# A change to a kernel

A Trainium2 kernel in raw Bass. Each change is traced through the code before it is run; then its result is given, and at the end why.

## The inputs

From the reference program:

~~~python
kernel_name = 'mk_gnn_preln_d2_gnn_r8_9c01ce'
~~~

The reference program's inputs, by name, type and shape:

~~~text
x: float32 [12500, 128]
src: int32 [212500]
dst: int32 [212500]
edge_attr_128: float32 [212500, 128]
edge_type_8: int32 [212500]
L0_gnn_W1: float32 [128, 128]
L0_gnn_b1: float32 [128]
L0_gnn_W2: float32 [128, 128]
L0_gnn_b2: float32 [128]
L1_gnn_basis1: float32 [4, 128, 128]
L1_gnn_comp1: float32 [8, 4]
L1_gnn_root1: float32 [128, 128]
L1_gnn_bias1: float32 [128]
L1_gnn_basis2: float32 [4, 128, 128]
L1_gnn_comp2: float32 [8, 4]
L1_gnn_root2: float32 [128, 128]
L1_gnn_bias2: float32 [128]
~~~

## The kernel

This version passes the check below. Parts that the changes do not touch are left out, as marked.

~~~python
from contextlib import ExitStack, contextmanager
import numpy as np
import concourse.bass as bass
from concourse import mybir
ALU = mybir.AluOpType
ACT = mybir.ActivationFunctionType
F32 = mybir.dt.float32
BF16 = mybir.dt.bfloat16
I32 = mybir.dt.int32
AX_X = mybir.AxisListType.X
P = 128
F = 128
# ... lines 13 to 67 left out
class Graph:
    def __init__(self, nc, ctx, N, E):
        self.N, self.E = N, E
        self.NBLK = -(-N // P)
        self.NBX = self.NBLK + 1
        self.NG = -(-(-(-E // GE)) // (2 * UNROLL)) * (2 * UNROLL)
        self.NT = self.NG * TG
        self.QP = self.NG // 4
        self.EQ = 4 * GE
        self.ELAST = E - (self.NG - 1) * GE
        self.NROWS = self.NBLK * P
        self.TRASH = self.NROWS
        assert 0 < self.ELAST <= GE and self.ELAST % TG == 0 and self.QP <= P
# ... lines 81 to 105 left out
        NBX, NT, NG = self.NBX, self.NT, self.NG
        self.xs = sb("xs", [P, NBX, F])
# ... lines 108 to 197 left out
def add_window(nc, dve, g, sums, window, s_pass, s_sum, entry, number, start=0):
# ... lines 199 to 201 left out
    for mask, at in ((g.mask_hi, b), (g.mask_lo, b + 1)):
        to = sums[:, bass.ds(at, 1), :].rearrange("p a r -> p (a r)")
        nc.vector.scalar_tensor_tensor(to, window, mask[:, bass.ds(entry, 1)], to, ALU.mult, ALU.add).then_inc(s_sum, 1)
# ... lines 205 to 215 left out
def prepare(nc, g, so, x, src, dst, edge_type, W1, b1, W2, b2, basis, comp, root, bias):
    N, E, NG, NBLK, NBX, QP, EQ = g.N, g.E, g.NG, g.NBLK, g.NBX, g.QP, g.EQ
    CB = 3
# ... lines 219 to 223 left out
    PART = NCH // 3
    WIDE = (QP - 1) // 32 * 32
    PIECES = 3 if WIDE else 2
    bounds = [0, PART * CB, 2 * PART * CB, NBX]
# ... lines 228 to 233 left out
    with ExitStack() as ctx:
# ... lines 235 to 238 left out
        wide = [sb(f"ids{k}", [P, EQ], I32) for k in range(3)]
        ids = [wide[k][0:QP, :] for k in range(3)]
        idf = [ids[k].bitcast(F32) for k in range(3)]
        spare = sb("spare", [P, max(EQ, g.NT)], I32)
        idt = spare[0:QP, 0:EQ]
        parts = sb("parts", [QP, 2, EQ], BF16)
        span = sb("span", [QP, 2, 4])
# ... lines 246 to 250 left out
        off_i = sb("off_i", [P, NG], I32)
        widest = sb("widest", [P, 1])
        fits = sb("fits", [P, 2])
        done_i = sb("done_i", [P, NG], I32)
        done_f = done_i[:, :].bitcast(F32)
        part_i = sb("part_i", [P, 1], I32)
        iota_i = sb("iota_i", [P, R], I32)
        pow2_i = sb("pow2_i", [P, 1], I32)
        dst_i = spare[:, 0:g.NT]
        scaled = sb("scaled", [F, F])
        digits = [wide[1][:, 0:EQ // 2].bitcast(BF16)[:, k * NTA:(k + 1) * NTA] for k in range(2)]
        pick = wide[1][:, EQ // 2:].bitcast(F32)
        one_hi = [wide[0][:, :].bitcast(BF16)[:, k * SLAB * DIG:(k + 1) * SLAB * DIG] for k in range(2)]
        one_lo = [spare[:, :].bitcast(BF16)[:, k * SLAB * LOW:(k + 1) * SLAB * LOW] for k in range(2)]
        bin_i = sb("bin_i", [P, P], I32)
        part_j = sb("part_j", [P, 2], I32)
        part_f = sb("part_f", [P, 2])
        bin_hi = sb("bin_hi", [P, P])
        bin_lo = sb("bin_lo", [P, P])
        agree = sb("agree", [P, DIG // 2 * LOW])
        agree_hi = sb("agree_hi", [P, P])
        before = sb("before", [P, P])
        upto = sb("upto", [P, P])
        by_bin = sb("by_bin", [P, DIG // 2 * LOW])
        sums8 = sb("sums8", [P, LOW])
        hist = sb("hist", [P, 1])
        end = sb("end", [P, 1])
        room = spare[:, SLAB * LOW:]
        ended = room[:, 0:NMAIN // 2].bitcast(BF16)
        fix_i = [room[:, NMAIN // 2 + k * P:NMAIN // 2 + k * P + NFIX] for k in range(2)]
        fix_f = room[:, NMAIN // 2 + 2 * P:NMAIN // 2 + 2 * P + NFIX].bitcast(F32)
        hist_b = room[:, NMAIN // 2 + 3 * P:NMAIN // 2 + 4 * P].bitcast(F32)
        assert SLAB * LOW + NMAIN // 2 + 4 * P <= EQ
        two_p = sb("two_p", [P, 1])
        neglog = sb("neglog", [P, P])
        b2b = sb("b2b", [P, F])
        bsum = sb("bsum", [P, F])
        bpart = [sb(f"bpart{k}", [P, F], BF16) for k in range(3)]
        basis_sb = [sb(f"basis_sb{k}", [F, NBASIS, F]) for k in range(2)]
        comp_sb = [sb(f"comp_sb{k}", [P, R * NBASIS]) for k in range(2)]
        bn = sb("bn", [P, NBX, 6])
        bn_tmp = sb("bn_tmp", [P, NBX])
        h = [sb(f"h{k}", [P, CB, F]) for k in range(NH)]
        rest = [sb(f"rest{k}", [P, CB, F]) for k in range(NR)]
        split = [sb(f"split{k}", [P, CB, 3, F], BF16) for k in range(NSP)]
        s_binned = sem("p_binned")
        s_counted = sem("p_counted")
        s_pads = sem("p_pads")
        s_x = [sem(f"p_x{k}") for k in range(3)]
        s_ids = [sem(f"p_ids{k}") for k in range(3)]
        s_idf = sem("p_idf")
        s_col_tr = sem("p_col_tr")
        s_col = sem("p_col")
        s_wrel = sem("p_wrel")
        s_weights = sem("p_weights")
        s_iota = sem("p_iota")
        s_chain = sem("p_chain")
        s_parts = sem("p_parts")
        s_rows = sem("p_rows")
        s_last = sem("p_last")
        s_span = sem("p_span")
        s_span_out = sem("p_span_out")
        s_span_in = sem("p_span_in")
        s_neglog = sem("p_neglog")
        s_bsum = sem("p_bsum")
        s_bn = sem("p_bn")
        s_norm = sem("p_norm")
        s_std = sem("p_std")
        s_h = sem("p_h")
        s_part1 = sem("p_part1")
        s_rest1 = sem("p_rest1")
        s_part2 = sem("p_part2")
        s_part3 = sem("p_part3")
        s_split_out = [sem(f"p_split_out{k}") for k in range(NSP)]
        x_rest = N - (NBLK - 1) * P
        x_main = x[0:(NBLK - 1) * P, :].rearrange("(b p) f -> p b f", p=P)
        ids_in = (dst, src, edge_type)
        block = ctx.enter_context(nc.Block())
        @block.sync
        def _(sp):
# ... lines 331 to 342 stand in the diff
                sp.dma_start(g.split_dram[c * CB * P:(c + 1) * CB * P, :].rearrange("(b p) f -> p b f", p=P),
                             split[k][:, :, :, :].rearrange("p b k f -> p b (k f)")).then_inc(s_split_out[k], 16)
            def store_rows():
                sp.wait_ge(s_parts, 1)
                for half in range(2):
                    for s in range(4):
                        sp.dma_start(g.rows_dram[:, half, :].rearrange("(q s) e -> q s e", s=4)[:, s, :],
                                     parts[:, half, s * GE:(s + 1) * GE]).then_inc(s_rows, 16)
            sp.wait_ge(s_ids[1], 16 * PIECES)
            sp.dma_start(g.last_dram.rearrange("(a e) -> a e", a=1), ids[1][QP - 1:QP, EQ - GE:EQ]).then_inc(s_last, 16)
            sp.wait_ge(s_span, 2)
            for k in range(2):
                sp.dma_start(g.span_dram[k, :].rearrange("(q s) -> q s", s=4), span[:, k, :]).then_inc(s_span_out, 16)
            sp.wait_ge(s_span_out, 32)
            sp.dma_start(span_b[:, :, :], g.span_dram.partition_broadcast(P)).then_inc(s_span_in, 16)
            for c in range(PART):
                store(c)
            store_rows()
            for c in range(PART, NCH):
                store(c)
            sp.wait_ge(s_rows, 8 * 16)
            for k in range(NSP):
                sp.wait_ge(s_split_out[k], 16 * len(range(k, NCH, NSP)))
        @block.gpsimd
        def _(pool):
            nc.gpsimd.memset(g.ident[:, :], 0.0).then_inc(s_iota, 1)
            pool.wait_ge(s_iota, 1)
            nc.gpsimd.affine_select(out=g.ident[:, :], in_=g.ident[:, :], compare_op=ALU.not_equal, fill=1.0,
                                    base=0, pattern=[[-1, P]], channel_multiplier=1).then_inc(s_iota, 1)
            nc.gpsimd.iota(part_i[:, :], [[0, 1]], base=0, channel_multiplier=1).then_inc(s_iota, 1)
            nc.gpsimd.iota(iota_i[:, :], [[1, R]], base=0, channel_multiplier=0).then_inc(s_iota, 1)
            nc.gpsimd.iota(first_i[:, :], [[P, NG]], base=0, channel_multiplier=0).then_inc(s_iota, 1)
            nc.gpsimd.iota(done_i[:, :], [[1, NG // 4], [0, 4]], base=1 - SETTLE // 4, channel_multiplier=0).then_inc(s_iota, 1)
            nc.gpsimd.iota(bin_i[:, :], [[1, P]], base=0, channel_multiplier=0).then_inc(s_iota, 1)
            nc.gpsimd.iota(so.unit_row[:, 0:NMAIN], [[UNIT, NMAIN]], base=0, channel_multiplier=0).then_inc(s_iota, 1)
            pool.wait_ge(s_weights, 16 * 12)
            chain = Chain(pool, s_wrel)
            for k in range(2):
                for r in range(R):
                    w = g.wrel[k][:, r * F:(r + 1) * F]
                    for b in range(NBASIS):
                        c = r * NBASIS + b
                        chain(nc.gpsimd.tensor_scalar(scaled[:, :] if b else w, basis_sb[k][:, b, :], comp_sb[k][:, c:c + 1], None, ALU.mult))
                        if b:
# ... lines 387 to 397 stand in the diff
            act.dma_start(g.b1c[:, :], b1.rearrange("(f a) -> f a", a=1)).then_inc(s_weights, 16)
            for k in range(2):
                act.dma_start(comp_sb[k][:, :], comp[k].rearrange("r b -> (r b)").partition_broadcast(P)).then_inc(s_weights, 16)
                act.dma_start(basis_sb[k][:, :, :], basis[k].rearrange("b i o -> i b o")).then_inc(s_weights, 16)
                act.dma_start(g.wroot[k][:, :], root[k]).then_inc(s_weights, 16)
                act.dma_start(g.biasb[k][:, :], bias[k].partition_broadcast(P)).then_inc(s_weights, 16)
            def columns(turn):
                col = (g.dstcol, g.srccol, g.etcol)[turn]
                for s in range(4):
                    act.wait_ge(s_col_tr, turn * 4 + s + 1)
                    nc.scalar.activation(col[:, :].rearrange("p (q s j) -> p s j q", s=4, j=TG)[:, s],
                                         g.bank[s][:, 0:TG * QP].rearrange("p (j q) -> p j q", j=TG), ACT.Copy).then_inc(s_col, 1)
            def deviation(k):
                rstd = g.rstd[:, bounds[k]:bounds[k + 1]]
                act.wait_ge(s_norm, 2 * k + 1)
                nc.scalar.activation(rstd, rstd, ACT.Sqrt, bias=g.eps[:, 0:1]).then_inc(s_std, 1)
            def second_part(c):
                act.wait_ge(s_rest1, c + 1)
                nc.scalar.activation(split[c % NSP][:, :, 1, :], rest[c % NR][:, :, :], ACT.Copy).then_inc(s_part2, 1)
            def split_chunk(c):
                need(act, s_rest1, c - NH + 1)
                for i in range(c * CB, c * CB + CB):
                    nc.scalar.activation(h[c % NH][:, i - c * CB, :], g.xs[:, i, :], ACT.Relu,
                                         bias=g.shift[:, i:i + 1], scale=g.rstd[:, i:i + 1]).then_inc(s_h, 1)
                act.wait_ge(s_h, c * CB + CB)
                need(act, s_split_out[c % NSP], c // NSP * 16)
                nc.scalar.activation(split[c % NSP][:, :, 0, :], h[c % NH][:, :, :], ACT.Copy).then_inc(s_part1, 1)
# ... lines 425 to 432 stand in the diff
                    split_chunk(c)
                    if c == 2 * PART + 3:
                        columns(2)
                    if k < 2 and c == bounds[k + 1] // CB - 3:
                        deviation(k + 1)
            for c in range(NCH - LAG, NCH):
                second_part(c)
        @block.tensor
        def _(pe):
            pe.wait_ge(s_iota, 8)
            def turn_ids(k):
                pe.wait_ge(s_idf, k + 1)
                for s in range(4):
                    need(pe, s_col, k * 4 + s - 3)
                    for j in range(TG):
                        ins = nc.tensor.transpose(g.bank[s][:, j * QP:(j + 1) * QP],
                                                  idf[k][:, s * GE + j:(s + 1) * GE:TG], g.ident[0:QP, 0:QP])
                    ins.then_inc(s_col_tr, 1)
            turn_ids(0)
            pe.wait_ge(s_neglog, 1)
            pe.wait_ge(s_weights, 16 * 12)
            nc.tensor.matmul(g.bank[4][:, 0:F], neglog[:, :], g.w2[:, :], start=True, stop=True).then_inc(s_bsum, 1)
            turn_ids(1)
            joint, totals, ends = g.bank[5][:, 0:DIG // 2 * LOW], g.bank[5][:, 64:65], g.bank[5][:, 65:66]
            for n, (c0, count) in enumerate(slabs):
                pe.wait_ge(s_binned, n + 1)
                for c in range(0, count, 8):
                    ins = nc.tensor.matmul(joint, one_hi[n % 2][:, c * DIG:(c + 8) * DIG], one_lo[n % 2][:, c * LOW:(c + 8) * LOW],
                                           start=n == 0 and c == 0, stop=n == len(slabs) - 1 and c == count - 8)
                ins.then_inc(s_counted, 1)
            turn_ids(2)
            pe.wait_ge(s_binned, len(slabs) + 1)
            for b in range(LOW):
                ins = nc.tensor.matmul(totals, pick[:, b * P:(b + 1) * P], sums8[:, b:b + 1], start=b == 0, stop=b == LOW - 1)
            ins.then_inc(s_counted, 1)
            pe.wait_ge(s_binned, len(slabs) + 2)
            nc.tensor.matmul(g.bank[6][:, 0:P], hist_b, before[:, :], start=True, stop=True)
            nc.tensor.matmul(ends, upto[:, :], hist[:, :], start=True, stop=True).then_inc(s_counted, 1)
            pe.wait_ge(s_binned, len(slabs) + 3)
            nc.tensor.matmul(g.bank[7][:, 0:NMAIN], g.ones3[:, :], ended, start=True, stop=True).then_inc(s_counted, 1)
        @block.vector
        def _(dve):
            chain = Chain(dve, s_chain)
            v = nc.vector
            v.memset(g.xs[:, NBLK - 1:NBX, :], 0.0).then_inc(s_pads, 1)
            v.memset(ids[0][WIDE:QP, :], PAD_DST).then_inc(s_pads, 1)
            v.memset(ids[1][WIDE:QP, :], g.TRASH).then_inc(s_pads, 1)
            v.memset(ids[2][WIDE:QP, :], R).then_inc(s_pads, 1)
            chain(v.memset(so.zeros[:, :], 0.0))
            chain(v.memset(neglog[:, :], -LOG2))
            chain(v.memset(g.eps[:, :], EPS))
            def to_floats(k):
                if k == 0:
                    dve.wait_ge(s_parts, 1)
                if k == 1:
                    dve.wait_ge(s_last, 16)
                dve.wait_ge(s_ids[k], 16 * PIECES)
                v.tensor_copy(idf[k], ids[k]).then_inc(s_idf, 1)
            def group_spans():
                by_group = [ap.rearrange("q (s e) -> q s e", s=4) for ap in (idf[0], idt.bitcast(F32))]
                dve.wait_ge(s_idf, 1)
                v.tensor_reduce(span[:, 0, :], by_group[0], AX_X, ALU.min).then_inc(s_span, 1)
                chain(v.scalar_tensor_tensor(by_group[1], by_group[0], float(PAD_DST), by_group[0], ALU.is_lt, ALU.mult))
                v.tensor_reduce(span[:, 1, :], by_group[1], AX_X, ALU.max).then_inc(s_span, 1)
            def dst_parts():
                dve.wait_ge(s_ids[0], 16 * PIECES)
                chain(v.tensor_scalar(idt, ids[0], 7, None, ALU.arith_shift_right))
                chain(v.tensor_copy(parts[:, 0, :], idt))
                chain(v.tensor_scalar(idt, ids[0], P - 1, None, ALU.bitwise_and))
                v.tensor_copy(parts[:, 1, :], idt).then_inc(s_parts, 1)
            def moments(k):
                dve.wait_ge(s_x[k], 32 if k == 2 else 16)
                for b in range(bounds[k], bounds[k + 1]):
                    v.bn_stats(bn[:, b, :], g.xs[:, b, :]).then_inc(s_bn, 1)
            def variance(k):
                dve.wait_ge(s_bn, bounds[k + 1])
                norm_stats(nc, chain, g, bn, bn_tmp, slice(bounds[k], bounds[k + 1]))
                v.engine_nop().then_inc(s_norm, 1)
            def scales(k):
                dve.wait_ge(s_std, k + 1)
                norm_scale(nc, chain, g, slice(bounds[k], bounds[k + 1]))
                v.engine_nop().then_inc(s_norm, 1)
            def third_part(c):
                dve.wait_ge(s_part2, c + 1)
                v.tensor_tensor(split[c % NSP][:, :, 2, :], rest[c % NR][:, :, :], split[c % NSP][:, :, 1, :],
                                ALU.subtract).then_inc(s_part3, 1)
            def split_chunks(c0, c1):
                for c in range(c0, c1):
                    need(dve, s_part3, c - NR + 1)
                    dve.wait_ge(s_part1, c + 1)
                    v.tensor_tensor(rest[c % NR][:, :, :], h[c % NH][:, :, :], split[c % NSP][:, :, 0, :],
                                    ALU.subtract).then_inc(s_rest1, 1)
                    if c >= LAG:
                        third_part(c - LAG)
            def constants():
                dve.wait_ge(s_iota, 8)
                chain(v.tensor_copy(g.part[:, :], part_i[:, :]))
                chain(v.tensor_copy(g.iota_c[:, :, :], bin_i[:, :].unsqueeze(2).to_broadcast([P, P, TG])))
                chain(v.tensor_copy(g.iota_r[:, :], iota_i[:, :]))
                chain(v.tensor_copy(first, first_i[:, :]))
                chain(v.tensor_scalar(g.trash_row[:, :], g.part[:, :], float(g.TRASH + 1), None, ALU.add))
            def low_bits():
                dve.wait_ge(s_col, 4)
                chain(v.tensor_copy(dst_i, g.dstcol[:, :]))
                chain(v.tensor_scalar(dst_i, dst_i, P - 1, None, ALU.bitwise_and))
                chain(v.tensor_copy(g.local16[:, :], dst_i))
# ... lines 539 to 570 left out
            def same_partition():
                blk = so.src_blk[:, :].rearrange("p (g j) -> p g j", j=TG)
                to = so.within[:, :].rearrange("p (g j) -> p g j", j=TG)
                chain(v.memset(to[:, :, 0], 0.0))
                for j in range(1, TG):
                    chain(v.tensor_tensor(to[:, :, j], blk[:, :, j], blk[:, :, 0], ALU.is_equal))
                    for k in range(1, j):
                        chain(v.tensor_tensor(off_f[:, 0:g.NA], blk[:, :, j], blk[:, :, k], ALU.is_equal))
                        chain(v.tensor_tensor(to[:, :, j], to[:, :, j], off_f[:, 0:g.NA], ALU.add))
            def count_slabs(n0, n1):
                for n in range(n0, min(n1, len(slabs))):
                    c0, count = slabs[n]
                    need(dve, s_counted, n - 1)
                    for to, size, digit in ((one_hi[n % 2], DIG, digits[0]), (one_lo[n % 2], LOW, digits[1])):
                        ins = v.tensor_tensor(to[:, 0:count * size].rearrange("p (c d) -> p c d", d=size),
                                              g.iota_c[:, 0:size, 0].unsqueeze(1).to_broadcast([P, count, size]),
                                              digit[:, c0:c0 + count].unsqueeze(2).to_broadcast([P, count, size]), ALU.is_equal)
                    ins.then_inc(s_binned, 1)
            def bin_sums():
                dve.wait_ge(s_counted, len(slabs))
                chain(v.tensor_tensor(by_bin[:, :], g.bank[5][:, 0:DIG // 2 * LOW], agree[:, :], ALU.mult))
                chain(v.tensor_reduce(sums8[:, :], by_bin[:, :].rearrange("p (i b) -> p b i", b=LOW), AX_X, ALU.add))
            def histogram():
                dve.wait_ge(s_counted, len(slabs) + 1)
                chain(v.tensor_copy(hist[:, :], g.bank[5][:, 64:65]))
                v.tensor_copy(hist_b, hist[:, :].to_broadcast([P, P])).then_inc(s_binned, 1)
            def unit_ends():
                dve.wait_ge(s_counted, len(slabs) + 2)
                chain(v.tensor_copy(end[:, :], g.bank[5][:, 65:66]))
                v.tensor_scalar(ended, so.unit_row[:, 0:NMAIN], end[:, 0:1], None, ALU.is_ge).then_inc(s_binned, 1)
            def fix_units():
                row, up = fix_i[0], fix_i[1]
                to_row, to_blk, to_off = so.unit_row[:, NMAIN:], so.unit_blk[:, NMAIN:], so.unit_off[:, NMAIN:]
                chain(v.tensor_copy(row, g.bank[6][:, 0:NFIX]))
                chain(v.tensor_scalar(up, row, UNIT - 1, None, ALU.add))
                chain(v.tensor_scalar(up, up, -UNIT, None, ALU.bitwise_and))
                chain(v.tensor_scalar(row, row, -2, None, ALU.bitwise_and))
                chain(v.tensor_scalar(to_row, row, g.NA * GE - UNIT, None, ALU.min))
                chain(v.tensor_tensor(up, up, to_row, ALU.subtract))
                chain(v.tensor_copy(fix_f, up))
                chain(v.tensor_scalar(fix_f, fix_f, two_p[:, 0:1], None, ALU.is_gt))
                chain(v.tensor_scalar(to_off, so.iota_f[:, 0:NFIX], -float(P), BIG, ALU.mult, ALU.add))
                chain(v.tensor_tensor(to_off, to_off, fix_f, ALU.mult))
                chain(v.tensor_scalar(to_off, to_off, -BIG, None, ALU.add))
                chain(v.tensor_scalar(to_blk, bin_i[:, 0:NFIX], NBX - 1, None, ALU.min))
            def main_units():
                dve.wait_ge(s_counted, len(slabs) + 3)
                chain(v.tensor_copy(so.unit_blk[:, 0:NMAIN], g.bank[7][:, 0:NMAIN]))
                chain(v.tensor_scalar(so.unit_off[:, 0:NMAIN], g.bank[7][:, 0:NMAIN], -float(P), None, ALU.mult))
            def duplicates():
                chain(v.tensor_scalar(pow2_i[:, :], g.part[:, :], -float(1 << 23), 190.0 * (1 << 23), ALU.mult, ALU.add))
                chain(v.tensor_copy(g.pow2[:, :].bitcast(I32), pow2_i[:, :]))
                chain(v.tensor_scalar(g.dup_above[:, :], pow2_i[:, :].bitcast(F32), 2.5, None, ALU.mult))
                v.memset(g.cnt[:, :, :], 0.0)
                v.memset(g.zero16[:, :], 0.0)
                v.memset(g.ones3[:, :], 1.0)
                chain(v.memset(g.bias3[:, :], 0.0))
                chain(v.memset(g.coef[0:2, :], 1.0))
                chain(v.memset(g.coef[0:1, :], float(P)))
            def group_bases():
                dve.wait_ge(s_span_in, 16)
                chain(v.tensor_tensor(off_f[:, :], span_b[:, 1, :], span_b[:, 0, :], ALU.subtract))
                chain(v.reduce_max(widest[:, :], off_f[:, :], AX_X))
                chain(v.tensor_scalar(fits[:, 0:1], widest[:, :], float(P), None, ALU.is_lt))
                chain(v.tensor_tensor(g.base_f[:, :], span_b[:, 0, :], first, ALU.subtract))
                chain(v.scalar_tensor_tensor(g.base_f[:, :], g.base_f[:, :], fits[:, 0:1], first, ALU.mult, ALU.add))
                chain(v.tensor_copy(g.base[:, :], g.base_f[:, :]))
            def group_blocks():
                chain(v.tensor_scalar(g.blk[:, :], g.base[:, :], 7, None, ALU.arith_shift_right))
                chain(v.tensor_scalar(off_i[:, :], g.base[:, :], P - 1, None, ALU.bitwise_and))
                chain(v.tensor_copy(blk_f[:, :], g.blk[:, :]))
                chain(v.tensor_copy(off_f[:, :], off_i[:, :]))
                chain(v.tensor_copy(done_f, done_i[:, :]))
                chain(v.tensor_tensor(done_f, done_f, blk_f[:, :], ALU.subtract))
                chain(v.reduce_max(widest[:, :], done_f, AX_X))
            def group_masks():
                chain(v.tensor_scalar(fits[:, 1:2], widest[:, :], 0.0, fits[:, 0:1], ALU.is_le, ALU.mult))
                chain(v.tensor_scalar(g.mask_hi[:, :], off_f[:, :], g.part[:, 0:1], None, ALU.is_le))
                chain(v.tensor_scalar(g.mask_lo[:, :], g.mask_hi[:, :], -1.0, 1.0, ALU.mult, ALU.add))
                chain(v.tensor_scalar(g.neg_nid[:, :], g.base_f[:, :], g.part[:, 0:1], -1.0, ALU.add, ALU.mult))
                chain(v.tensor_scalar(blk_f[:, :], blk_f[:, :], float(P), g.part[:, 0:1], ALU.mult, ALU.add))
                chain(v.scalar_tensor_tensor(g.nid_res[:, :], g.mask_lo[:, :], float(P), blk_f[:, :], ALU.mult, ALU.add))
                chain(v.tensor_copy(g.ctl[:, :], fits[:, :]))
            def wanted():
                chain(v.tensor_scalar(off_f[:, :], g.neg_nid[:, :], -1.0, None, ALU.mult))
                chain(v.tensor_copy(off_i[:, :], off_f[:, :]))
                chain(v.tensor_scalar(off_i[:, :], off_i[:, :], P - 1, None, ALU.bitwise_and))
                chain(v.tensor_copy(g.want[:, :], off_i[:, :]))
            def biases():
                dve.wait_ge(s_bsum, 1)
                chain(v.tensor_tensor(bsum[:, :], g.bank[4][:, 0:F], b2b[:, :], ALU.add))
                for k in range(3):
                    chain(v.tensor_copy(bpart[k][:, :], bsum[:, :]))
                    chain(v.tensor_tensor(bsum[:, :], bsum[:, :], bpart[k][:, :], ALU.subtract))
                    for j in range(TG):
                        chain(v.tensor_copy(g.bias3[32 * k:32 * k + 1, j * F:(j + 1) * F], bpart[k][32 * k:32 * k + 1, :]))
# ... lines 667 to 675 stand in the diff
            chain(v.tensor_scalar(g.neg_b1[:, :], g.b1c[:, :], -1.0, None, ALU.mult))
            split_chunks(0, 2)
            moments(1)
            split_chunks(2, 3)
            variance(1)
            split_chunks(3, 4)
            constants()
            split_chunks(4, 5)
            low_bits()
            split_chunks(5, 6)
            source_blocks()
            split_chunks(6, 8)
            count_slabs(0, 2)
            split_chunks(8, 9)
            bin_constants()
            split_chunks(9, PART)
            scales(1)
            split_chunks(PART, PART + 1)
            count_slabs(2, 4)
            split_chunks(PART + 1, PART + 2)
            moments(2)
            split_chunks(PART + 2, PART + 3)
            variance(2)
            bin_masks()
            split_chunks(PART + 3, PART + 4)
            count_slabs(4, 6)
            split_chunks(PART + 4, PART + 5)
            count_slabs(6, len(slabs))
            split_chunks(PART + 5, PART + 6)
            to_floats(2)
            bin_sums()
            split_chunks(PART + 6, PART + 7)
            bin_picks()
            split_chunks(PART + 7, PART + 8)
            duplicates()
            split_chunks(PART + 8, PART + 9)
            group_bases()
            split_chunks(PART + 9, 2 * PART)
            scales(2)
            split_chunks(2 * PART, 2 * PART + 1)
            histogram()
            split_chunks(2 * PART + 1, 2 * PART + 2)
            group_blocks()
            unit_ends()
            split_chunks(2 * PART + 2, 2 * PART + 4)
            group_masks()
            split_chunks(2 * PART + 4, 2 * PART + 5)
            fix_units()
            split_chunks(2 * PART + 5, 2 * PART + 6)
            wanted()
            main_units()
            split_chunks(2 * PART + 6, 2 * PART + 7)
            same_partition()
            split_chunks(2 * PART + 7, 2 * PART + 9)
            biases()
            split_chunks(2 * PART + 9, NCH)
            for c in range(NCH - LAG, NCH):
                third_part(c)
def filter_layer(nc, g, so, edge_attr, src):
    N, E, NG, NA, NBX = g.N, g.E, g.NG, g.NA, g.NBX
    NE = 4
    NTO = 4
    NU = 4
    HALF = TG // 2
    with ExitStack() as ctx:
        def sb(name, shape, dt=F32):
            return ctx.enter_context(nc.sbuf_tensor(name, shape, dt))
        def sem(name):
            return nc.alloc_semaphore(name)
        edges = [sb(f"edges{k}", [P, TG, F]) for k in range(NE)]
        rows = [sb(f"rows{k}", [2, GE], BF16) for k in range(NE)]
        low = [sb(f"low{k}", [P, GE], BF16) for k in range(NE)]
        src_row = [sb(f"src_row{k}", [P, GE], I32) for k in range(2)]
        unit = [sb(f"unit{k}", [P, UNITS, UNIT // P, F + 1]) for k in range(NU)]
        unit_hot = [sb(f"unit_hot{k}", [P, UNITS, UNIT // P, P]) for k in range(2)]
        place = sb("place", [P, TG])
        win = [sb(f"win{k}", [P, 3 * F], BF16) for k in range(NE)]
        edges_t = [sb(f"edges_t{k}", [F, GE]) for k in range(2)]
        log1p = [sb(f"log1p{k}", [F, GE]) for k in range(2)]
        soft = [sb(f"soft{k}", [F, GE]) for k in range(2)]
# ... lines 756 to 810 left out
        def _(sp):
            def load_edges(s, k):
                need(sp, s_tr, s.at(NE - 1))
                if isinstance(s.i, int) and s.c == NG - 1 and g.ELAST < GE:
                    sp.dma_start(edges[k][0:g.ELAST // TG, :, :],
                                 edge_attr[(NG - 1) * GE:E, :].rearrange("(p j) f -> p j f", j=TG)).then_inc(s_edges[k], 16)
# ... lines 817 to 1059 left out
        def _(dve):
# ... lines 1061 to 1085 left out
            def message(s, to, lag, bank):
                v.tensor_tensor(to[:, :, 0:F], bank[:, :].rearrange("p (j f) -> p j f", j=TG),
# ... lines 1088 to 1120 left out
            def add_unit(b, m):
# ... lines 1122 to 1125 left out
                to = g.xs[:, bass.ds(at, 1), :].rearrange("p a f -> p (a f)")
                need(dve, s_added, b.at(lag) * UNITS + m)
                v.tensor_tensor(to, to, reduced[m], ALU.add).then_inc(s_added, 1)
# ... lines 1129 to 1240 left out
def make_table(nc, g, hacc):
    NBLK = g.NBLK
    HL = 2
    ML = HL + 2
    with ExitStack() as ctx:
# ... lines 1246 to 1270 left out
        s_x = sem("t_x")
# ... lines 1272 to 1289 left out
        def _(act):
            def step(s):
                if s.live(HL, NBLK):
# ... lines 1293 to 1295 left out
                    nc.scalar.activation(h[k][:, :], one(g.xs, s.at(HL)), ACT.Relu, bias=shift[k][:, 0:1],
# ... lines 1297 to 1330 left out
        def _(dve):
# ... lines 1332 to 1337 left out
            def step(s):
# ... lines 1339 to 1346 left out
                if s.live(0, NBLK):
                    need(dve, s_added, s.at(0) + 1)
                    v.tensor_tensor(one(g.xs, s.at(0)), one(g.xs, s.at(0)), added[k0][:, :], ALU.add).then_inc(s_x, 1)
# ... lines 1350 to 1352 left out
                if s.live(0, NBLK):
                    need(dve, s_x, s.at(0) + 1)
                    apart(dve, g.gate)
                    v.bn_stats(bn[k0][:, :], one(g.xs, s.at(0))).then_inc(s_bn, 1)
# ... lines 1357 to 1389 left out
def convolve(nc, g, hacc, which, out):
    NG = g.NG
    sums = hacc if which == 0 else g.xs
# ... lines 1393 to 1397 left out
    NBLK = g.NBLK
    TAIL = max(AHEAD + 4, OUT0 + 4 * (NBLK - 1) + 1 - NG) if weigh else AHEAD + 4
    HALF = R * F // 2
    with ExitStack() as ctx:
# ... lines 1402 to 1496 left out
        else:
            @block.sync
            def _(sp):
                rest = g.N - (NBLK - 1) * P
                def settled():
                    def store(t):
                        need(sp, s_sum, settled_sums(t))
                        sp.dma_start(out[bass.ds(t * P, P), :], one(g.xs, t)).then_inc(s_out, 16)
# ... lines 1505 to 1509 left out
                def finish():
# ... lines 1511 to 1516 left out
                    with sp.Fori(0, NBLK - 1) as t:
                        sp.dma_start(out[bass.ds(t * P, P), :], one(g.xs, t)).then_inc(s_out, 16)
                for_order(sp, g, settled, None, finish)
                need(sp, s_sum, 2 * NG)
                sp.dma_start(out[(NBLK - 1) * P:g.N, :], g.xs[0:rest, NBLK - 1, :]).then_inc(s_out, 16)
# ... lines 1522 to 1645 left out
        def _(dve):
# ... lines 1647 to 1662 left out
            def copy_left(t, k, used):
# ... lines 1664 to 1669 left out
                v.tensor_tensor(one(g.xs, t), one(g.xs, t), own_part[:, :], ALU.add).then_inc(s_nodes, 1)
# ... lines 1671 to 1762 left out
~~~

## The check

Each version is built for the chip and then run in the instruction-level simulator with its race detector on. The run must end, and the outputs must be finite and agree with the reference within bounds. A version can fail by a data race, a semaphore race, a deadlock, NaN or inf, wrong values, a read of memory that it has not written, or a refusal by the build. The simulator fills memory that was never written with NaN and refuses most reads of bytes that still belong to an earlier tile.

## Change 1, to the kernel above

~~~diff
--- before.py
+++ after.py
@@ -331,12 +331,11 @@
             if WIDE:
                 for k, ap in enumerate(ids_in):
                     sp.dma_start(ids[k][0:WIDE, :], ap[0:WIDE * EQ].rearrange("(q e) -> q e", e=EQ)).then_inc(s_ids[k], 16)
-            for k, ap in enumerate(ids_in):
-                sp.wait_ge(s_pads, k + 2)
-                sp.dma_start(ids[k][WIDE:QP - 1, :],
-                             ap[WIDE * EQ:(QP - 1) * EQ].rearrange("(q e) -> q e", e=EQ)).then_inc(s_ids[k], 16)
-                sp.dma_start(ids[k][QP - 1:QP, 0:E - (QP - 1) * EQ],
-                             ap[(QP - 1) * EQ:E].rearrange("(a e) -> a e", a=1)).then_inc(s_ids[k], 16)
+            for k in range(3):
+                to = min(bounds[k + 1], NBLK - 1)
+                sp.dma_start(g.xs[:, bounds[k]:to, :], x_main[:, bounds[k]:to, :]).then_inc(s_x[k], 16)
+            sp.wait_ge(s_pads, 1)
+            sp.dma_start(g.xs[0:x_rest, NBLK - 1, :], x[(NBLK - 1) * P:N, :]).then_inc(s_x[2], 16)
             def store(c):
                 k = c % NSP
                 sp.wait_ge(s_part3, c + 1)
@@ -387,11 +386,12 @@
                             chain(nc.gpsimd.tensor_tensor(w, w, scaled[:, :], ALU.add))
         @block.scalar
         def _(act):
-            for k in range(3):
-                to = min(bounds[k + 1], NBLK - 1)
-                act.dma_start(g.xs[:, bounds[k]:to, :], x_main[:, bounds[k]:to, :]).then_inc(s_x[k], 16)
-            act.wait_ge(s_pads, 1)
-            act.dma_start(g.xs[0:x_rest, NBLK - 1, :], x[(NBLK - 1) * P:N, :]).then_inc(s_x[2], 16)
+            for k, ap in enumerate(ids_in):
+                act.wait_ge(s_pads, k + 2)
+                act.dma_start(ids[k][WIDE:QP - 1, :],
+                             ap[WIDE * EQ:(QP - 1) * EQ].rearrange("(q e) -> q e", e=EQ)).then_inc(s_ids[k], 16)
+                act.dma_start(ids[k][QP - 1:QP, 0:E - (QP - 1) * EQ],
+                             ap[(QP - 1) * EQ:E].rearrange("(a e) -> a e", a=1)).then_inc(s_ids[k], 16)
             act.dma_start(g.w2[:, :], W2).then_inc(s_weights, 16)
             act.dma_start(b2b[:, :], b2.partition_broadcast(P)).then_inc(s_weights, 16)
             act.dma_start(g.w1[:, :], W1).then_inc(s_weights, 16)
@@ -425,8 +425,8 @@
                 if c >= LAG:
                     second_part(c - LAG)
             columns(0)
+            columns(1)
             deviation(0)
-            columns(1)
             for k in range(3):
                 act.wait_ge(s_norm, 2 * k + 2)
                 for c in range(bounds[k] // CB, bounds[k + 1] // CB):
@@ -667,9 +667,9 @@
             dst_parts()
             to_floats(0)
             to_floats(1)
+            group_spans()
             moments(0)
             variance(0)
-            group_spans()
             scales(0)
             dve.wait_ge(s_weights, 16 * 12)
             v.tensor_scalar(neglog[:, :], neglog[:, :], g.b1c[:, 0:1], None, ALU.add).then_inc(s_neglog, 1)
~~~

### Trace

1. The diff, hunk by hunk.
 - Sync block: the tail loads of `ids[k][WIDE:QP-1]` and `ids[k][QP-1:QP]` (`s_ids[k]`) leave; three `g.xs` loads plus the last-block load (`s_x[k]`, `s_pads >= 1`) arrive.
 - Scalar block, head: the reverse exchange, with `act.wait_ge(s_pads, k + 2)` before each pair of id loads.
 - Scalar block, body: order becomes `columns(0)`, `columns(1)`, `deviation(0)`. Touches `s_col_tr`, `s_col`, `s_norm`, `s_std`, banks 0-3, `g.srccol`, `g.rstd`.
 - Vector block: `group_spans()` moves before `moments(0)`. Touches `span`, `idt`, `idf[0]`, `s_span`.

2. Do the moved id loads still follow their pads? The Vector memsets increment `s_pads` in order: 1 for `g.xs`, 2, 3, 4 for `ids[0..2][WIDE:QP]`. For k = 0, 1, 2 the scalar queue waits for 2, 3, 4. The sync loads cover rows `0:WIDE`, disjoint from the memsets. Closed by `act.wait_ge(s_pads, k + 2)`.

3. Can `s_ids[k]` now be met early, since two queues feed it? With `WIDE` nonzero, PIECES is 3 and three DMAs add 16 each, total 48. Readers wait for `16 * PIECES` = 48, which is the total; with `WIDE` zero it is 2 DMAs and 32. The Trainium skill's page on DMA says only the full count means all data landed, and the full total is what is awaited.

4. The `g.xs` loads: `x_main` goes to blocks below `NBLK - 1`, and the memset covers `NBLK - 1:NBX`. The partial block's load stands behind `sp.wait_ge(s_pads, 1)`. `s_x[0]` and `s_x[1]` get 16, `s_x[2]` gets 32, matching `32 if k == 2 else 16` in `moments`. Nothing opens there.

5. Does sync stall early? It waits for `s_pads` 1, then `s_ids[1]` 48, fed by the scalar queue after `s_pads` 3. The Vector engine issues all four memsets before any wait. `last_dram` is then stored, `s_last` reaches 16, and `to_floats(1)` proceeds.

6. `group_spans()` earlier: it waits `s_idf >= 1`, given by `to_floats(0)`. Its write to `idt` follows the copy `v.tensor_copy(parts[:, 1, :], idt)`, whose `s_parts` was awaited in `to_floats(0)`. PE only reads `idf[0]`. Sync gets `s_span` = 2 sooner. No conflict.

7. Does `columns(1)` before `deviation(0)` still find its producer? First call, `columns(0)`: it waits for `s_col_tr` 1..4. PE runs `turn_ids(0)` on `s_idf >= 1`; `need(pe, s_col, 0*4 + s - 3)` is at most 0. So `s_col_tr` reaches 4 and `s_col` reaches 4.

8. Second call, turn = 1, s = 0: `act.wait_ge(s_col_tr, 5)`. The fifth increment is the first of `turn_ids(1)`. Before it PE holds `pe.wait_ge(s_neglog, 1)`, then the matmul into bank 4. So `s_col_tr` stays at 4 until `s_neglog` is 1.

9. Who raises `s_neglog`? The Vector line `v.tensor_scalar(neglog[:, :], ...).then_inc(s_neglog, 1)`, reached in program order after `moments(0)`, `variance(0)`, `scales(0)` and the `s_weights` wait. `scales(0)` opens with `dve.wait_ge(s_std, 0 + 1)`.

10. Who raises `s_std`? Only `deviation(k)` on the scalar engine: `nc.scalar.activation(rstd, rstd, ACT.Sqrt, ...).then_inc(s_std, 1)`. `deviation(0)` now stands behind `columns(1)`. Its own condition `s_norm >= 1` is met by `variance(0)`, but the scalar sequence never gets there. `deviation(1)` and `deviation(2)` come later still.

11. Could another path release one link? The prepare blocks for PE and scalar are printed at these points, with one `s_neglog` increment in the printed Vector program. The left-out Vector helpers are called later than the blocked `scales(0)`, so even an unseen increment there could not run. In the former order, `deviation(0)` ran after `columns(0)`, gave `s_std` 1, then `s_neglog` 1, then `turn_ids(1)`. The cycle is thus new: scalar waits `s_col_tr` 5, PE waits `s_neglog` 1, Vector waits `s_std` 1, scalar owes `s_std`.

12. Remaining places: the weights loads precede `columns(0)` on the scalar queue, so `s_weights` reaches 192 and does not help. Sync later stands at `store(0)` for `s_part3`, a victim only.

13. Weighing: the exchanged loads and moved spans close by their waits. The cycle holds on every schedule and needs no timing. The forecast is a deadlock in `prepare`, with semaphores resting at `s_col_tr` 4, `s_neglog` 0 and `s_std` 0.

Verdict before the run: it deadlocks (chance of passing: 2 in 100).

### Result

The version deadlocked.

~~~text
DeadlockException: Deadlock detected!
simulate(): machine quiescent with 22 timeline(s) still parked — deadlock:
  core 0 I-1023: parked on SemWait { wait: SyncWait { sync_type: semaphore, id: 136, ant_name: Some("p_std"), wait_mode: sem_ge_imm, wait_value: Some(1), wait_reg: None }, receive_overhead_ns: 7 }
  core 0 I-1587: parked on SemWait { wait: SyncWait { sync_type: semaphore, id: 96, ant_name: Some("barrier_Pool_Activation_PE_DVE_SP_gather"), wait_mode: sem_ge_imm, wait_value: Some(4), wait_reg: None }, receive_overhead_ns: 8 }
  core 0 I-417: parked on SemWait { wait: SyncWait { sync_type: semaphore, id: 120, ant_name: Some("p_col_tr"), wait_mode: sem_ge_imm, wait_value: Some(5), wait_reg: None }, receive_overhead_ns: 8 }
[cut]
~~~

## Trying a fix

Step 10 of the trace names the fault. The message agrees: `p_std` parked at wait value 1 is the Vector wait in `scales(0)`, and `p_col_tr` at 5 is the scalar wait of `columns(1)`; the rest is cut. A repair has to issue `deviation(0)` before `columns(1)`, as only that line order closed the cycle.

~~~diff
--- before.py
+++ after.py
@@ -426,6 +426,6 @@
                     second_part(c - LAG)
             columns(0)
+            deviation(0)
             columns(1)
-            deviation(0)
             for k in range(3):
                 act.wait_ge(s_norm, 2 * k + 2)
~~~

With `deviation(0)` second, `s_std` reaches 1 once `variance(0)` has raised `s_norm`, then `s_neglog` rises and `turn_ids(1)` gives `s_col_tr` 5. The exchanged loads keep their pad waits and full counts of 48 or 32. The earlier `group_spans()` needs only `s_idf` 1 and the ordered `idt`. What remains is a second fault hidden by the deadlock, such as a race in the exchanged loads seen by a later left-out reader; it weighs little. Chance of passing: 90 in 100.

The patched version passed the check.

The pass confirms that the restored order ends the deadlock, with the exchanged loads and the earlier `group_spans()` kept; it was not run on a chip. The patched version is the first kernel with just those moves, so the run tested them together, but not each by itself. The patch cures the fault and gives up only `columns(1)` ahead of `deviation(0)`. "A repair has to issue `deviation(0)` before `columns(1)`" is too strong: calling `turn_ids(1)` before `pe.wait_ge(s_neglog, 1)` would also open the cycle.

## Why change 1 failed

The deciding rule comes from the code: each engine runs its program in order, and a ring of waits with no outside increment never opens. Before the change, `deviation(0)` stood ahead of `columns(1)`, so `s_std` rose without waiting for `turn_ids(1)`, and Vector could go on to raise `s_neglog`. The printed part of the message shows the scalar and Vector waits of the ring; PE's wait for `s_neglog` is read from the code. A chip would hang too (not run); the Trainium skill's page on debugging hangs lists unsatisfiable semaphore waits as a cause.

The trace in hindsight. The forecast was right, by the real cause; steps 8 to 10 decided it. One supporting claim is false. Step 11: "The left-out Vector helpers are called later than the blocked `scales(0)`"; `norm_stats`, whose body is not printed, is called in `variance(0)`, before it. Its arguments `nc, chain, g, bn, bn_tmp` and a slice do not include `s_neglog`, so the ring stands. The patched version's pass in the simulator is consistent with steps 2 to 6 on the moved loads and spans, which it keeps.

To carry over. When calls are reordered on one engine, take each wait that moved ahead of an increment and follow its producer through the other engines' program order, checking whether that chain comes back to the increment now left behind.
